# A change to a kernel

A Trainium2 kernel in raw Bass. Each change is traced through the code before it is run; then its result is given, and at the end why.

## The inputs

From the reference program:

~~~python
kernel_name = 'mk_decoder_preln_d1_seqx_r4_0ad0e3'
~~~

The reference program's inputs, by name, type and shape:

~~~text
x: float32 [8, 512, 256]
ctx_512: float32 [8, 512, 128]
L0_attn_W_qkv: float32 [768, 256]
L0_attn_b_qkv: float32 [768]
L0_attn_W_out: float32 [256, 256]
L0_attn_b_out: float32 [256]
L0_xattn_Wk: float32 [256, 256]
L0_xattn_bk: float32 [256]
L0_xattn_Wq: float32 [256, 256]
L0_xattn_bq: float32 [256]
L0_xattn_Wv: float32 [256, 256]
L0_xattn_bv: float32 [256]
L0_xattn_Wck: float32 [128, 256]
L0_xattn_bck: float32 [256]
L0_xattn_Wcq: float32 [256, 256]
L0_xattn_bcq: float32 [256]
L0_xattn_Wcv: float32 [128, 256]
L0_xattn_bcv: float32 [256]
L0_xattn_Wp: float32 [256, 256]
L0_xattn_bp: float32 [256]
L0_ffn_Wg: float32 [256, 16]
L0_ffn_w1: float32 [16, 256, 1024]
L0_ffn_w2: float32 [16, 1024, 256]
~~~

## The kernel

This version passes the check below. Parts that the changes do not touch are left out, as marked.

~~~python
from contextlib import ExitStack
import numpy as np
import concourse.bass as bass
from concourse import mybir
F32 = mybir.dt.float32
F16 = mybir.dt.float16
BF16 = mybir.dt.bfloat16
U32 = mybir.dt.uint32
ALU = mybir.AluOpType
ACT = mybir.ActivationFunctionType
AX_X = mybir.AxisListType.X
P = 128
NB, T, D, DC = 8, 512, 256, 128
H, HD = 16, 16
TT = T // P
FT = D // P
GH = 4
NG = H // GH
# ... lines 19 to 25 stand in the diff
STACK = 3 * HD
MROWS = STACK + 2
PAIRS = H // 2
S_BANKS = ((1, 2), (0, 1), (2, 0)) * 10 + ((1, 2), (1, 0))
WSCALE = 16.0
# ... lines 31 to 40 stand in the diff
def q_from(kind, kt):
    return kt * P if kind == "B" else 0
class Body:
    def __init__(self, kind, prev, nxt, nx2, n, dn=0, route=False):
# ... lines 45 to 60 stand in the diff
        return self.base[sem] + self.i * self.stride.get(sem, 0) + k if self.stride.get(sem, 0) \
            else self.base[sem] + k
    def batch(self, ahead=0):
        n = self.n + ahead
        if n < NB:
            return n + self.dn * self.i if self.dn else n
        b = (n - NB) // 2
        return b + (self.dn // 2) * self.i if self.dn else b
    def counts(self):
        c, run, prep, had = {}, self.kind is not None, self.nxt, self.prev is not None
        c["scores_q"] = c["max_done"] = (2 * (SLOTS - LEAD) if run else 0) + (2 * LEAD if prep else 0)
# ... lines 72 to 75 left out
        c["scores_k"] = c["exp_done"] = 2 * SLOTS if run else 0
# ... lines 77 to 80 left out
        c["recip_done"] = c["attn_mul"] = int(had)
        c["attn_hi"] = c["attn_out"] = FT if self.n == 24 else int(self.fin is not None)
        c["recip_stored"] = 16 * int(had)
# ... lines 84 to 95 stand in the diff
        for s in ("rope_in", "rope_cos", "rope_sin", "rope_out"):
            c[s] = rope
        c["swap_in_0"] = c["swap_in_1"] = 16 * rope if self.n >= 0 else 0
        for j in range(4):
            c[f"first_swap_{j}"] = 32 if self.n < 0 else 0
        c["hi_out"] = c["lo_out"] = 4 if self.nx2 else 0
        c["parts_stored"] = 128 if self.nx2 else 0
        c["stack_in"] = 16 * len(LOADS) if prep else 0
        c["v_out"] = 4 if prep else 0
        c["x_out"] = 2 if self.fin else 0
# ... lines 106 to 108 left out
        c["scattered"] = c["back_scattered"] = 16 * TT * rt
# ... lines 110 to 112 left out
    def av(self, t):
        kind = self.kind if t >= 3 else self.prev
        if not kind:
            return None
        half = (t + 1) % 2
        unit = (t - 3 - half) % SLOTS
        first = q_from(kind, unit % 8 // 2)
        q0, q1 = max(first, half * T // 2), (half + 1) * T // 2
        return (t < 3, unit, q0, q1, q0 == first) if q0 < q1 else None
    def av_count(self, t):
        return sum(self.av(i) is not None for i in range(t + 1))
# ... lines 124 to 143 stand in the diff
            return ("jobs_done" if self.n == -2 else "rope_in" if self.n < 0 else "negmax_rows" if self.kind else "route_dve"), 0
        _, name, j = self.jobs()[idx]
        if name == "proj" and self.n < 0:
            return "rope_in", 1
        if name == "proj":
            return ("rope_in" if self.nx2 == "A" else "lo_out"), j + 1
        if name == "negmax":
            return "negmax_rows", (j if j else 4) if self.kind else 1
        return {"xT": ("xT_lo", j + 1), "ctxT": ("ctxT_lo", 1), "zT": ("zT_out", j + 1), "v": ("v_out", 2 * j + 2),
                "out": ("x_out", j + 1), "logits": ("route_dve", 2),
                "count": ("route_dve", 12)}[name]
ROUTE_STEPS = 18
LOADS = [(qk, hh, rows, kept) for qk, halves in ((0, ((0, 0, 1), (1, 0, 2))), (1, ((0, 0, 2), (2, 1, 1))))
         for rows, kept in ((half[0], half[1:]) for half in halves) for hh in range(2)]
def plan():
    blocks = [
        (1, [Body(None, None, None, "A", -2)]),
        (1, [Body(None, None, "A", "A", -1)]),
        (1, [Body("A", None, "A", "A", 0)]),
        (1, [Body("A", "A", "A", "A", n) for n in range(1, 6)]),
# ... lines 164 to 173 left out
    for (_, (first,)), (_, (second,)) in (blocks[0:2],):
        first.ahead = second
# ... lines 176 to 197 left out
def need(eng, sem, value):
    if not isinstance(value, int) or value > 0:
        eng.wait_ge(sem, value)
def build(nc, a):
    blocks, total = plan()
    ctx = ExitStack()
    with ctx:
        def sb(name, shape, dt):
            return ctx.enter_context(nc.sbuf_tensor(name, shape, dt))
        def sem(name):
            return ctx.enter_context(nc.semaphore(name))
# ... lines 209 to 213 left out
        psK = ctx.enter_context(nc.psum_tensor("psK", [P, RING_K, T], F32))
        psO = ctx.enter_context(nc.psum_tensor("psO", [P, T], F32))
        psM = ctx.enter_context(nc.psum_tensor("psM", [P, T], F32))
        X = sb("X", [P, NB, TT * D], F32)
# ... lines 218 to 222 left out
        xn = sb("xn", [P, TT, D], F32)
        xT = sb("xT", [P, 2, FT, T], F16)
# ... lines 225 to 245 left out
        ctxT = shared[:, 1536:2048].bitcast(F16).rearrange("p (a t) -> p a t", a=2)
        zT = shared[:, 2048:3072].rearrange("p (f t) -> p f t", f=FT)
# ... lines 248 to 259 left out
        negmax = sb("negmax", [P, 2, S_UNITS // NG], F32)
        mrows = sb("mrows", [TT * GH, 2, P], F16)
        stats = sb("stats", [P, TT, 6], F32)
        lnt = sb("lnt", [P, 7, TT], F32)
        rstd = sb("rstd", [P, TT], F32)
# ... lines 265 to 301 left out
        later_x = [sem(f"x{n}_in") for n in range(2, NB)]
# ... lines 303 to 321 left out
        def product(out, left, right, ks):
            steps = [(k, x, y) for k in ks for x, y in products]
# ... lines 324 to 357 left out
        def _(sp):
# ... lines 359 to 363 left out
            for j, src in enumerate((a["L0_attn_b_out"], a["L0_xattn_bp"])):
                sp.dma_start(bias_o[:, j, :], src.rearrange("(o n) -> o n", o=1).to_broadcast([P, D])).then_inc(bias_in, 16)
            for j, src in enumerate((a["L0_attn_b_qkv"][2 * D:3 * D], a["L0_xattn_bv"], a["L0_xattn_bcv"])):
                sp.dma_start(bias_v[:, j, :], src.rearrange("(o n) -> o n", o=1).to_broadcast([P, D])).then_inc(bias_in, 16)
            def load_x(n):
                sp.dma_start(X[:, n, :].rearrange("p (t d) -> p t d", t=TT),
                             a["x"][n].rearrange("(t p) d -> p t d", p=P)).then_inc(later_x[n - 2], 16)
# ... lines 371 to 383 left out
            for b in stretches(sp, blocks):
                np_ = 1 - b.parity
                jobs = b.jobs()
                for t in range(SLOTS):
# ... lines 388 to 399 left out
                    if b.route and t == 14:
                        need(sp, s["x_out"], b.at("x_out", 2 if b.fin else 0))
                        gb = b.batch(-1) if b.kind is None else b.batch(-2)
                        sp.dma_start(a["out"][bass.ds(gb, 1)].rearrange("o (t p) d -> p (o t) d", p=P),
                                     X[:, bass.ds(gb, 1), :].rearrange("p o (t d) -> p (o t) d", t=TT)).then_inc(s["x_stored"], 16)
# ... lines 405 to 436 left out
                    if t == b.recip_slot and b.prev:
# ... lines 438 to 444 left out
                    if b.nxt and t in b.load_slots:
# ... lines 446 to 448 left out
                        for i in [i for i, slot in enumerate(b.load_slots) if slot == t]:
# ... lines 450 to 453 left out
                                         ).then_inc(s["stack_in"], 16)
                    for slot, name, j in jobs:
# ... lines 456 to 462 stand in the diff
                                             parts[:, qk, ft, half, :]).then_inc(s["parts_stored"], 16)
                    if 0 <= b.n <= 5 and t in FILL_SLOTS and 6 * b.n + FILL_SLOTS.index(t) < 33:
# ... lines 465 to 476 left out
            sp.wait_ge(s["scattered"], total["scattered"])
            def load_rows(e, c):
                sp.dma_start(rows_sb[c], rows_dram[bass.ds(e * CAP, CAP), :].rearrange("(s p) m -> p s m", p=P)
# ... lines 480 to 482 left out
            with sp.Fori(0, E // 2 - 1) as i:
                for c in range(2):
# ... lines 485 to 490 left out
                    sp.dma_start(w2_sb[c], a["L0_ffn_w2"][bass.ds(i * 2 + 2 + c, 1)].rearrange("o (k p) m -> p (o k) m", p=P)
# ... lines 492 to 496 left out
        def _(pe):
            def keep_warm(out, n):
                for _ in range(n):
                    nc.tensor.matmul(out, wo1[:, 0, 0, 0:P], wo1[:, 0, :, :], start=True, stop=True, skip_group_check=True)
            def keep_last(b, name, j):
                if (name, j) == ("out", 0):
                    pe.wait_ge(s["max_done"], total["max_done"])
                    for done, k, n in (("recip_done", 1, 6), ("recip_stored", 16, 12), ("recip_in", 16 * FT, 5), ("attn_mul", 1, 4),
                                       ("attn_sum", 1, 2)):
                        pe.wait_ge(s[done], b.at(done, k))
                        keep_warm(psS[:, 0, :], n)
                if (name, j) == ("zT", 0):
# ... lines 509 to 517 stand in the diff
                if b.n == -1:
                    pe.wait_ge(cst_set, 15)
                    pe.wait_ge(s["rope_in"], b.at("rope_in"))
# ... lines 521 to 525 left out
                for t in range(SLOTS):
                    av = b.av(t)
                    if av:
# ... lines 529 to 531 left out
                        if first:
                            need(pe, s["exp_done"], b.at("exp_done", 0 if prev else 2 * unit + 4))
                            if not prev and unit == 0:
                                pe.wait_ge(s["v_out"], b.at("v_out"))
                            if kt == 0:
                                need(pe, s["av_out"], b.at("av_out", int(b.prev is not None) + g))
# ... lines 538 to 542 left out
                    def maxima():
# ... lines 544 to 555 left out
                        banks = S_BANKS[u // 2]
                        for hh in range(2):
                            rows = slice(PART * hh, PART * hh + STACK)
                            mm = nc.tensor.matmul(psS[:, banks[hh], 0:n], stack_of(par, 0)[rows, hp, qt * P:(qt + 1) * P],
                                                  stack_of(par, 1)[rows, hp, 0:n], start=True, stop=kind != "B",
                                                  skip_group_check=kind == "B")
                            if kind != "B":
                                mm.then_inc(s["scores_q"], 1)
                        if kind == "B":
                            for hh in range(2):
                                rows = slice(PART * hh, PART * (hh + 1))
                                nc.tensor.matmul(psS[:, banks[hh], n - P:n], unit_a[rows, :], mask_q[rows, :], start=False,
                                                 stop=False, skip_group_check=True)
                            for hh in range(2):
                                rows = slice(PART * hh, PART * (hh + 1))
                                mm = nc.tensor.matmul(psS[:, banks[hh], n - PART:n], unit_b[rows, :], mask_q[rows, 0:PART],
                                                      start=False, stop=True, skip_group_check=True)
                                mm.then_inc(s["scores_q"], 1)
                    def exponents():
                        if not b.kind:
                            return
# ... lines 577 to 583 stand in the diff
                        hp = 2 * g + t % 2
                        for hh in range(2):
                            rows = slice(PART * hh, PART * hh + MROWS)
                            mm = nc.tensor.matmul(psK[:, banks[hh], q0:T], stack_of(b.parity, 1)[rows, hp, kt * P:(kt + 1) * P],
                                                  stack_of(b.parity, 0)[rows, hp, q0:T],
                                                  start=True, stop=b.kind != "B", skip_group_check=b.kind == "B")
                            if b.kind != "B":
                                mm.then_inc(s["scores_k"], 1)
                        if b.kind == "B":
                            for hh in range(2):
                                rows = slice(PART * hh, PART * (hh + 1))
                                nc.tensor.matmul(psK[:, banks[hh], q0:q0 + PART], unit_a[rows, :], mask_k[rows, PART:P], start=False,
                                                 stop=False, skip_group_check=True)
                            for hh in range(2):
                                rows = slice(PART * hh, PART * (hh + 1))
                                mm = nc.tensor.matmul(psK[:, banks[hh], q0:q0 + P], unit_b[rows, :], mask_k[rows, :], start=False,
                                                      stop=True, skip_group_check=True)
# ... lines 601 to 608 stand in the diff
                        if b.n == 24:
                            keep_last(b, name, j)
                        freed = b.freed(idx - 1)
                        if not (b.n < 0 and name == "proj" and j) and (b.n != 24 or (name, j) not in (("out", 1), ("zT", 1))):
                            need(pe, s[freed[0]], b.at(*freed))
# ... lines 614 to 621 stand in the diff
                            pe.wait_ge(s["ctx_in"], b.at("ctx_in", 16))
                            for tt in range(TT):
                                mm = nc.tensor.transpose(psM[:, tt * P:(tt + 1) * P], ctx_sb[:, tt, :], ident)
                        elif name == "proj":
                            ft, qk = j // 2, j % 2
                            if j == 0 and b.nx2 != "C":
                                pe.wait_ge(s["xT_lo"], b.at("xT_lo", 2))
                                if b.n < 0:
                                    pe.wait_ge(w_lo, 1)
                            if b.nx2 == "C" and qk == 1:
                                pe.wait_ge(s["ctxT_lo"], b.at("ctxT_lo", 1))
                                mm = product(psM[:, :], lambda x, k: wc[:, 0, x, ft * P:(ft + 1) * P],
                                             lambda y, k: ctxT[:, y, :], range(1))
                            else:
                                def w(x, k):
                                    if b.nx2 == "A":
                                        return wqkv[:, x, k, qk * D + ft * P:qk * D + (ft + 1) * P]
                                    return wx[:, 3 if b.nx2 == "C" else qk, x, k, ft * P:(ft + 1) * P]
                                mm = product(bank, w, lambda y, k: xT[:, y, k, :], range(FT))
                        elif name == "v":
                            for i in range(2):
                                tt = 2 * j + i
                                out = psM[:, i * D:(i + 1) * D]
                                if b.nxt == "C":
                                    mm = product(out, lambda x, k: ctxT[:, x, tt * P:(tt + 1) * P], lambda y, k: wc[:, 1, y, :],
                                                 range(1))
                                    continue
                                mm = product(out, lambda x, k: xT[:, x, k, tt * P:(tt + 1) * P],
                                             lambda y, k: wqkv[:, y, k, 2 * D:3 * D] if b.nxt == "A" else wx[:, 2, y, k, :],
                                             range(FT))
# ... lines 652 to 658 stand in the diff
                            w = wo1 if b.fin == "A" else wp
                            for i in range(2):
                                tt = 2 * j + i
                                mm = product(bank[:, i * D:(i + 1) * D], lambda x, k: attn[:, x, k, tt * P:(tt + 1) * P],
                                             lambda y, k: w[:, y, k, :], range(FT))
                        elif name == "logits":
                            pe.wait_ge(s["zT_out"], b.at("zT_out", 2))
                            pe.wait_ge(w_in, 16 * 9)
                            for tt in range(TT):
                                for k in range(FT):
                                    mm = nc.tensor.matmul(psM[:, tt * E:(tt + 1) * E], zT[:, k, tt * P:(tt + 1) * P],
                                                          wg[:, k, :], start=k == 0, stop=k == FT - 1)
                        elif name == "count":
                            pe.wait_ge(s["onehot_out"], b.at("onehot_out", 1))
                            for tt in range(TT + 1):
                                for o in range(min(tt + 1, TT)):
                                    w = tri if o == tt else ones_bf[:, :]
# ... lines 676 to 683 stand in the diff
                        pe.wait_ge(s["scattered"], total["scattered"])
                        keep_warm(psS[:, 0, :], 8)
            pe.wait_ge(s["route_dve"], total["route_dve"])
# ... lines 687 to 733 left out
        def _(act):
# ... lines 735 to 743 left out
            for b in stretches(act, blocks):
# ... lines 745 to 748 left out
                for t in range(SLOTS):
# ... lines 750 to 759 left out
                    elif b.fin and t == b.attn_slot:
                        act.wait_ge(*((s["attn_mul"], b.at("attn_mul", 1)) if b.fin == "A" else
# ... lines 762 to 782 left out
                    if b.kind:
# ... lines 784 to 786 left out
                        for i in range(2):
                            act.wait_ge(s["scores_k"], b.at("scores_k", 2 * t + i + 1))
                            nc.scalar.activation(probs[:, t % P_RING, i, q0:T], psK[:, S_BANKS[t][i], q0:T], ACT.Exp,
                                                 scale=SM_SCALE / (1 if b.kind == "A" else WSCALE ** 2)
                                                 ).then_inc(s["exp_done"], 1)
                    for idx, (slot, name, j) in enumerate(jobs):
                        if slot == t and name in ("xT", "zT", "ctxT", "proj", "negmax"):
                            act.wait_ge(s["jobs_done"], b.at("jobs_done", idx + 1))
                            if name == "xT":
                                need(act, s["v_out"], b.at("v_out"))
                                nc.scalar.copy(xT[:, 0, j, :], psM[:, :]).then_inc(s["xT_out"], 1)
                            elif name == "zT":
                                nc.scalar.copy(zT[:, j, :], job_bank(b, name, j)).then_inc(s["zT_out"], 1)
                            elif name == "ctxT":
                                nc.scalar.copy(ctxT[:, 0, :], psM[:, :]).then_inc(s["ctxT_out"], 1)
# ... lines 802 to 818 left out
                        if name == "proj" and b.nx2 == "A" and t == slot + (5 if b.n < 0 else 7):
                            act.wait_ge(s["rope_out"], b.at("rope_out", j + 1))
# ... lines 821 to 836 left out
            def step(e, c, loaded, ahead=True):
# ... lines 838 to 849 left out
            step(1, 1, 32)
            with act.Fori(0, E // 2 - 2) as i:
                step(i * 2 + 2, 0, i * 16 + 32)
                step(i * 2 + 3, 1, i * 16 + 48)
            step(E - 2, 0, 16 * (E // 2))
            step(E - 1, 1, 0, ahead=False)
        @block.vector
        def _(dve):
# ... lines 858 to 860 left out
            def expert_lo(e, c, which):
                src, dst, hi, out = ((w1_sb[c], w1_parts[c], w1_hi, w1_lo), (w2_sb[c], w2_parts[c], w2_hi, w2_lo))[which]
                dve.wait_ge(hi, e + 1)
                nc.vector.scalar_tensor_tensor(out=dst[:, 1, :, :], in0=src, scalar=WSCALE, in1=dst[:, 0, :, :],
                                               op0=ALU.mult, op1=ALU.subtract).then_inc(out, 1)
            def split_low(high, low, k):
# ... lines 867 to 878 stand in the diff
                    nc.vector.tensor_tensor(lnt[:, 1, :], mean_e, mean_o, ALU.subtract)
                    nc.vector.tensor_tensor(lnt[:, 2, :], ss_e, ss_o, ALU.add).then_inc(s["ln_step"], 1)
                    dve.wait_ge(s["ln_step"], b.at("ln_step", 3 * k - 2))
                    nc.vector.tensor_tensor(lnt[:, 3, :], lnt[:, 1, :], lnt[:, 1, :], ALU.mult).then_inc(s["ln_step"], 1)
                    nc.vector.tensor_scalar(lnt[:, 5, :], lnt[:, 0, :], 0.5, None, ALU.mult)
                    dve.wait_ge(s["ln_step"], b.at("ln_step", 3 * k - 1))
                    nc.vector.scalar_tensor_tensor(out=lnt[:, 4, :], in0=lnt[:, 3, :], scalar=D / 4.0, in1=lnt[:, 2, :],
                                                   op0=ALU.mult, op1=ALU.add).then_inc(s["ln_step"], 1)
# ... lines 887 to 907 stand in the diff
                    for j in range(2):
                        later, u, k = s_unit(b, t, j)
                        kind = has_s(b, later)
# ... lines 911 to 914 left out
                        n = (u % 8 // 2 + 1) * P if kind == "B" else T
# ... lines 916 to 918 left out
                        nc.vector.tensor_reduce(negmax[:, g % 2, at:at + 1], psS[:, S_BANKS[u // 2][j], 0:n], AX_X, ALU.max,
                                                negate=True).then_inc(s["max_done"], 1)
                    if t == b.recip_slot and b.prev:
# ... lines 922 to 925 left out
                    if b.n == 24 and t == 5:
# ... lines 927 to 929 left out
                        for ft in range(FT):
                            o = nc.vector.tensor_tensor(recipB[:, ft, :], packed[:, ft, :], recipB[:, ft, :], ALU.mult)
# ... lines 932 to 936 left out
                        for ft in range(FT):
                            dve.wait_ge(s["attn_hi"], b.at("attn_hi", ft + 1))
                            nc.vector.tensor_tensor(attn[:, 1, ft, :], recipB[:, ft, :], attn[:, 0, ft, :], ALU.subtract
# ... lines 940 to 942 left out
                    if ln and t in b.ln_steps and b.n != -1:
                        if b.nx2 == "A" and t == b.ln_steps[0]:
                            if b.n < 0:
# ... lines 946 to 958 stand in the diff
                        lo, hi = slice(0, PART), slice(PART, P)
                        neg = consts[:, P:2 * P]
                        nc.vector.tensor_copy(unit_a[lo, :], ident[lo, :]).then_inc(cst_set, 1)
# ... lines 962 to 973 left out
                    if b.n == -1 and t == 17:
                        nc.vector.tensor_scalar(bias_qk[:, 2:6, :], bias_qk[:, 2:6, :], WSCALE, None, ALU.mult)
# ... lines 976 to 984 left out
                    for slot, name, j in jobs:
                        if name == "proj" and b.n == -2 and t == slot + 2:
# ... lines 987 to 990 left out
                            nc.vector.tensor_tensor(rs_, rs_, rope_cs[:, 1, :], ALU.mult).then_inc(s["rope_sin"], 1)
                            dve.wait_ge(s["rope_cos"], b.at("rope_cos", j + 1))
                            dve.wait_ge(s["rope_sin"], b.at("rope_sin", j + 1))
                            nc.vector.tensor_tensor(rs_, rs_, rc, ALU.add).then_inc(s["rope_out"], 1)
                        if name == "proj" and b.n == -2 and t == slot + 5:
                            dve.wait_ge(s["hi_out"], b.at("hi_out", j + 1))
# ... lines 997 to 1003 stand in the diff
                        if name == "proj" and b.nx2 != "A":
                            ft, qk = j // 2, j % 2
                            dve.wait_ge(s["hi_out"], b.at("hi_out", j + 1))
                            nc.vector.scalar_tensor_tensor(
                                out=parts[:, qk, ft, 1, :], in0=psM[:, :],
                                scalar=bias_qk[:, 2 * "ABC".index(b.nx2) + qk, ft:ft + 1], in1=parts[:, qk, ft, 0, :],
                                op0=ALU.add, op1=ALU.subtract).then_inc(s["lo_out"], 1)
                        elif name == "negmax":
                            k = j if b.kind and j else (4 if b.kind else 1)
                            dve.wait_ge(s["negmax_hi"], b.at("negmax_hi", k))
                            nc.vector.scalar_tensor_tensor(out=mrows[:, 1, :], in0=psM[0:TT * GH, 0:P], scalar=1.0 / MSCALE,
                                                           in1=mrows[:, 0, :], op0=ALU.mult, op1=ALU.subtract
                                                           ).then_inc(s["negmax_rows"], 1)
                        elif name == "xT":
                            dve.wait_ge(s["xT_out"], b.at("xT_out", j + 1))
                            nc.vector.tensor_tensor(xT[:, 1, j, :], psM[:, :], xT[:, 0, j, :], ALU.subtract).then_inc(s["xT_lo"], 1)
                        elif name == "ctxT":
                            dve.wait_ge(s["ctxT_out"], b.at("ctxT_out", 1))
                            nc.vector.tensor_tensor(ctxT[:, 1, :], psM[:, :], ctxT[:, 0, :], ALU.subtract).then_inc(s["ctxT_lo"], 1)
                        elif name == "v":
                            dve.wait_ge(s["jobs_done"], done)
                            for i in range(2):
                                tt = 2 * j + i
                                nc.vector.scalar_tensor_tensor(
                                    out=V[:, np_, tt, :].rearrange("p (h c) -> p h c", h=PAIRS)[:, :, HD:3 * HD],
                                    in0=psM[:, i * D:(i + 1) * D].rearrange("p (h c) -> p h c", h=PAIRS), scalar=1.0 / WSCALE,
                                    in1=bias_v[:, "ABC".index(b.nxt), :].rearrange("p (h c) -> p h c", h=PAIRS),
                                    op0=ALU.mult, op1=ALU.add).then_inc(s["v_out"], 1)
                        elif name == "out":
                            dve.wait_ge(s["jobs_done"], done)
                            need(dve, s["x_bias"], b.at("x_bias", 0))
                            xs = X[:, bass.ds(b.batch(-1), 1), 2 * j * D:2 * (j + 1) * D].rearrange("p o d -> p (o d)")
                            nc.vector.scalar_tensor_tensor(out=xs, in0=job_bank(b, name, j), scalar=1.0 / WSCALE, in1=xs,
# ... lines 1037 to 1046 stand in the diff
                        def wide(j):
                            return rt[:, j, :].rearrange("p (t e) -> p t e", e=E)
                        def over(j):
                            return rs[:, j, :, None].to_broadcast([P, TT, E])
                        gb = b.batch(-1) if b.kind is None else b.batch(-2)
                        idx = [i for i, job in enumerate(jobs) if job[1] == "logits"][0]
                        if t == b.chain_slots[0]:
                            dve.wait_ge(s["jobs_done"], b.at("jobs_done", idx + 1))
                            logits = psM[:, 0:TT * E].rearrange("p (t e) -> p t e", e=E)
                            chain(nc.vector.tensor_reduce(rs[:, 0, :], logits, AX_X, ALU.max), 1)
                            chain(nc.vector.tensor_tensor(wide(0), logits, over(0), ALU.subtract), 2)
                        if t == b.chain_slots[1]:
# ... lines 1059 to 1061 left out
                            chain(nc.vector.tensor_tensor(wide(2), wide(1), over(2), ALU.mult), 5)
                            chain(nc.vector.tensor_reduce(rs[:, 3, :], wide(2), AX_X, ALU.max), 6)
                        if t == b.chain_slots[2]:
# ... lines 1065 to 1089 left out
            def rows_low(e, c):
                dve.wait_ge(rows_hi, e + 1)
                nc.vector.tensor_tensor(rowsT[c][:, 1, :, :], psR[c].rearrange("p (m s) -> p m s", m=FT), rowsT[c][:, 0, :, :],
                                        ALU.subtract).then_inc(rows_lo, 1)
            def relu_low(e, c, split=False):
                for f2 in range(FF // 2):
# ... lines 1096 to 1098 left out
                    nc.vector.scalar_tensor_tensor(out=hT[c][:, 1, 2 * f2:2 * f2 + 2, :], in0=psH[f2].rearrange("p (f s) -> p f s", f=2),
                                                   scalar=0.0, in1=hT[c][:, 0, 2 * f2:2 * f2 + 2, :],
                                                   op0=ALU.max, op1=ALU.subtract).then_inc(hid_lo, 1)
# ... lines 1102 to 1111 left out
            def step(e, c, loaded, put):
# ... lines 1113 to 1119 left out
            step(1, 1, 16, 0)
            step(2, 0, 16, 0)
            with dve.Fori(0, E // 2 - 2) as i:
                step(i * 2 + 3, 1, i * 16 + 32, i * 32 + 32)
                step(i * 2 + 4, 0, i * 16 + 32, i * 32 + 32)
# ... lines 1125 to 1128 left out
        def _(pool):
# ... lines 1130 to 1133 left out
                nc.gpsimd.memset(mconst.bitcast(F32), pair).then_inc(spare_set, 1)
            def rstd_of(b, k):
                need(pool, s["ln_var"], b.at("ln_var", k))
# ... lines 1137 to 1155 stand in the diff
                    if t == b.norm_slot and b.prev and b.kind:
                        pool.wait_ge(s["recip_in"], b.at("recip_in", 16 * FT))
                        pool.wait_ge(s["packed_0"], b.at("packed_0"))
                        pool.wait_ge(s["packed_1"], b.at("packed_1", PACKED))
                        nc.gpsimd.tensor_tensor(attn_b if b.prev == "B" else recipB[:, :, :], packed[:, :, :],
                                                recipB[:, :, :], ALU.mult).then_inc(s["attn_mul"], 1)
                        if b.prev == "C":
# ... lines 1163 to 1169 stand in the diff
                    for slot, name, j in jobs:
                        if name == "proj" and b.n == -2 and t == slot + 1:
                            pool.wait_ge(s["rope_in"], b.at("rope_in", j + 1))
                            need(pool, s["rope_out"], b.at("rope_out", j - 1))
                            nc.gpsimd.tensor_tensor(rope_bufs(b, j)[2], rope_bufs(b, j)[0], rope_cs[:, 0, :], ALU.mult
                                                    ).then_inc(s["rope_cos"], 1)
                        if name == "proj" and b.nx2 == "A" and b.n > -2:
                            rx, rs_, rc = rope_bufs(b, j)
                            if j == 0 and t == slot + 1 and b.n == -1:
                                pool.wait_ge(s["lo_out"], b.at("lo_out"))
                            if t == slot + 1:
                                pool.wait_ge(s["rope_in"], b.at("rope_in", j + 1))
                                if j > 1 or b.n < 0:
                                    need(pool, s["rope_out"], b.at("rope_out", j - 1))
                                nc.gpsimd.tensor_tensor(rc, rx, rope_cs[:, 0, :], ALU.mult
# ... lines 1185 to 1187 left out
                                nc.gpsimd.tensor_tensor(rs_, rs_, rope_cs[:, 1, :], ALU.mult
                                                        ).then_inc(s["rope_sin"], 1)
                                pool.wait_ge(s["rope_sin"], b.at("rope_sin", j + 1))
                                nc.gpsimd.tensor_tensor(rs_, rs_, rc, ALU.add
                                                        ).then_inc(s["rope_out"], 1)
                            if t == slot + (5 if b.n < 0 else 7):
# ... lines 1194 to 1200 stand in the diff
                        need(pool, s["x_out"], b.at("x_out", 2 if b.fin else 0))
                        gb = b.batch(-1) if b.kind is None else b.batch(-2)
                        nc.gpsimd.tensor_copy(back[:, :, 0:D], X[:, bass.ds(gb, 1), :].rearrange("p o (t d) -> p (o t) d", t=TT)
                                              ).then_inc(s["back_set"], 1)
                    if b.route and t == b.scatter_slots[0]:
                        pool.wait_ge(s["index_out"], b.at("index_out", 1))
                        nc.gpsimd.tensor_tensor(back[:, :, D], rs[:, 3, :], gate_scale[:, :], ALU.mult).then_inc(s["gate_set"], 1)
                        pool.wait_ge(rows_zero, 16 * 33)
                        pool.wait_ge(s["gate_set"], b.at("gate_set", 1))
                    if b.route:
                        for part in [i for i, slot in enumerate(b.scatter_slots) if slot == t]:
                            if b.kind:
                                pool.wait_ge(s["av_done"], b.at("av_done", b.av_count(t)))
                            tt = part % TT
                            to, rows, done = ((rows_dram, xn, s["scattered"]) if part < TT else
                                              (back_dram, back, s["back_scattered"]))
                            nc.gpsimd.indirect_dma_start(
                                out=to[:, :], out_offset=bass.IndirectOffsetOnAxis(ap=scatter_to[:, tt:tt + 1], axis=0),
                                in_=rows[:, tt, :], in_offset=None, bounds_check=E * CAP - 1, oob_is_err=False
# ... lines 1220 to 1239 left out
def _constants():
# ... lines 1241 to 1244 left out
    before = (i[:, None] < i[None, :]).astype(np.float32)
# ... lines 1246 to 1248 left out
    half = HD // 2
# ... lines 1250 to 1277 left out
~~~

## The check

Each version is built for the chip and then run in the instruction-level simulator with its race detector on. The run must end, and the outputs must be finite and agree with the reference within bounds. A version can fail by a data race, a semaphore race, a deadlock, NaN or inf, wrong values, a read of memory that it has not written, or a refusal by the build. The simulator fills memory that was never written with NaN and refuses most reads of bytes that still belong to an earlier tile. The race detector takes semaphore waits and drains, with what follows from them, as order. Queue order serves between TensorE's matmuls and transposes, except in the row-tile case below; on another engine it does not order a compute instruction's write after an earlier compute instruction's read, whatever the distance. It also counts as data races, when nothing orders them, two engines on one PSUM bank and 32-partition quadrant, reads included; two matmuls from different row tiles of one tiling mode into one bank and quadrant; and two Pool instructions in which different Q7 cores both read or both write the same 16 partitions, the cores being counted from each operand's start partition. A wait on an engine's compute instruction covers its earlier compute instructions. Most reads of SBUF or PSUM bytes last written under another tensor's name are refused, padding included.

## Change 1, to the kernel above

~~~diff
--- before.py
+++ after.py
@@ -19,7 +19,7 @@
 SLOTS = NG * TT * 2
 S_UNITS = H * TT
 RING_S = RING_K = 3
-LEAD = 12
+LEAD = 14
 E, CAP, F = 16, NB * T // 16, 1024
 FF = F // P
 PART = 64
@@ -31,10 +31,9 @@
 MSCALE = 1024.0
 SM_SCALE = HD ** -0.5
 P_RING = 4
+STORE_BEHIND = 2
 FILL_SLOTS = (17, 18, 22, 25, 30, 31)
 PACKED = 16 * 2 * FT
-WARM_JOB = {"A": {5: 2, 7: 2}, "C": {25: 2}}
-WARM_END = {"AA": {6: 2}, "AB": {6: 2, 7: 2}, "BB": {6: 2, 7: 2, 30: 2}, "C": {12: 3, 15: 2}}
 NO_ROW = 65536
 NEG = -1e30
 LN_EPS = 1e-5
@@ -45,16 +44,19 @@
         self.kind, self.prev, self.nxt, self.nx2, self.route = kind, prev, nxt, nx2, route
         self.parity = n % 2
         self.fin = prev if prev in ("A", "C") else None
-        self.attn_slot = 16 if kind else 7
+        self.attn_slot = {"A": 15, "B": 18, "C": 16, None: 7}[kind]
+        self.attn_low = {"A": 19, "B": 19, "C": 17, None: 8}[kind]
         self.scatter_slots = (27, 27, 28, 28, 29, 30, 31, 31) if kind else (28,) * 8
-        self.ln_steps = (2, 4, 5, 6) if kind else (2, 3, 4, 5)
-        self.route_steps = (11, 14, 16, 17) if kind else (12, 13, 14, 15)
-        self.chain_slots = (22, 23, 24, 25, 26) if kind else (22, 23, 23, 25, 25)
-        self.recip_slot, self.norm_slot = (7, 9) if kind else (5, 6)
-        self.load_slots = ((2, 3, 6, 7, 8, 9, 10, 11) if nxt == "A" else (1, 2, 3, 6, 7, 8, 9, 10)) if kind else (2, 2, 3, 3, 4, 4, 5, 5)
-        self.warm_job = WARM_JOB.get(kind, {})
-        self.warm_end = WARM_END.get(kind if route else (kind or "") + (nx2 or ""), {})
-        self.warm_rows = {16: 3} if kind == "B" else {0: 3}
+        self.own_ln = nx2 in ("A", "B") and not 1 <= n <= 6
+        self.next_ln = 0 <= n <= 5
+        self.ln_steps = {"A": (2, 4, 4, 5, 6), "B": (2, 8, 8, 9, 10)}.get(kind, (2, 3, 3, 4, 5))
+        self.next_steps = (14, 18, 26, 28, 29)
+        self.bias_slot = self.ln_steps[4] + 1
+        self.route_steps = (2, 8, 8, 12, 13) if kind else (12, 13, 13, 14, 15)
+        self.chain_slots = (22, 23, 24, 26, 27) if kind else (22, 23, 23, 25, 25)
+        self.recip_slot, self.norm_slot = {"A": (7, 9), "B": (7, 12), "C": (6, 9), None: (5, 6)}[kind]
+        self.load_slots = ((2, 3, 4, 5, 6, 8, 13, 14) if nxt == "A" else (1, 2, 3, 4, 5, 6, 13, 14)) if kind else (2, 2, 3, 3, 4, 4, 5, 5)
+        self.same_slot = ("v", "xT") if kind == "B" else ("v",)
         self.n, self.dn, self.ahead = n, dn, None
         self.base, self.stride, self.i = {}, {}, 0
     def at(self, sem, k=0):
@@ -84,12 +86,12 @@
         c["recip_in"] = 16 * FT * int(had)
         c["attn_sum"] = FT if self.n == 24 else int(self.prev == "C")
         c["jobs_done"] = len(self.jobs())
-        ln = int(self.nx2 in ("A", "B"))
+        ln = int(self.own_ln) + int(self.next_ln)
         rt = int(self.route)
         c["bn_done"] = c["ln_var"] = c["ln_rstd"] = c["ln_out"] = ln + rt
         c["ln_step"] = 3 * (ln + rt)
-        c["x_bias"] = ln
-        c["xT_out"] = c["xT_lo"] = 2 * ln
+        c["x_bias"] = int(self.nx2 in ("A", "B"))
+        c["xT_out"] = c["xT_lo"] = 2 * c["x_bias"]
         c["ctx_in"] = 16 * int(self.nx2 == "C")
         c["ctxT_out"] = c["ctxT_lo"] = int(self.nx2 == "C")
         rope = 4 * int(self.nx2 == "A")
@@ -124,20 +126,22 @@
     def jobs(self):
         out = []
         if self.nxt:
-            out += [(0 if self.kind else 2, "v", 0), (2 if self.kind else 4, "v", 1), (29, "negmax", 0)]
+            second = 3 if self.kind == "C" else 2
+            out += [(0 if self.kind else 2, "v", 0), (second if self.kind else 4, "v", 1)]
+            out += [({"A": 28, "B": 28, "C": 28, None: 27}[self.kind], "negmax", 0)]
         if self.kind:
-            out += [(5, "negmax", 1), (13, "negmax", 2), (21, "negmax", 3)]
+            out += [(4, "negmax", 1), (12, "negmax", 2), (21 if self.kind == "C" else 20, "negmax", 3)]
         if self.nx2 == "A":
-            out += [(6 if self.n < 0 else 7, "xT", 0), (7 if self.n < 0 else 9, "xT", 1)]
-            out += [(9 + 2 * j if self.n < 0 else 11 + 4 * j, "proj", j) for j in range(4)]
+            out += [(6, "xT", 0), (7 if self.n < 0 else 8, "xT", 1)]
+            out += [((9, 11, 13, 15) if self.n < 0 else (10, 14, 18, 23))[j:j + 1] + ("proj", j) for j in range(4)]
         if self.nx2 == "B":
-            out += [(8, "xT", 0), (10, "xT", 1), (14, "proj", 0), (16, "proj", 1), (18, "proj", 2), (22, "proj", 3)]
+            out += [(11, "xT", 0), (13, "xT", 1), (14, "proj", 0), (17, "proj", 1), (18, "proj", 2), (22, "proj", 3)]
         if self.nx2 == "C":
-            out += [(7, "ctxT", 0), (9, "proj", 0), (11, "proj", 1), (14, "proj", 2), (17, "proj", 3)]
+            out += [(9, "ctxT", 0), (13, "proj", 0), (15, "proj", 1), (17, "proj", 2), (18, "proj", 3)]
         if self.fin:
-            out += [(25 if self.nx2 == "A" else 24, "out", 0), (28, "out", 1)] if self.kind else [(8, "out", 0), (9, "out", 1)]
+            out += [(26 if self.kind == "A" else 25, "out", 0), (30, "out", 1)] if self.kind else [(8, "out", 0), (9, "out", 1)]
         if self.route:
-            out += [(19, "zT", 0), (20, "zT", 1), (22, "logits", 0), (25, "count", 0)]
+            out += [(19, "zT", 0), (20, "zT", 1), (22, "logits", 0), (26 if self.kind else 25, "count", 0)]
         return sorted(out, key=lambda j: j[0])
     def freed(self, idx):
         if idx < 0:
@@ -456,7 +460,7 @@
                         if name != "proj":
                             continue
                         ft, qk = j // 2, j % 2
-                        if t == (slot + 7 if b.n < 0 else (22, 25, 30, 31)[j] if b.nx2 == "A" else slot + 2):
+                        if t == (slot + 7 if b.n < 0 else (20, 22, 26, 31)[j] if b.nx2 == "A" else slot + STORE_BEHIND):
                             sp.wait_ge(s["lo_out"], b.at("lo_out", j + 1))
                             for half in range(2):
                                 sp.dma_start(parts_dram[b.parity, qk, ft, 1 - half if qk else half].rearrange("d (h t) -> h d t", h=PAIRS),
@@ -509,9 +513,6 @@
                     for done, k, n in (("x_out", 2, 6), ("ln_var", 1, 4), ("ln_rstd", 1, 7)):
                         pe.wait_ge(s[done], b.at(done, k))
                         keep_warm(psS[:, 0, :], n)
-            def spare_bank(b, t):
-                need(pe, s["exp_done"], b.at("exp_done", 2 * t))
-                return psK[:, 3 - sum(S_BANKS[t]), :]
             pe.wait_ge(cst_in, 16)
             for b in stretches(pe, blocks):
                 np_ = 1 - b.parity
@@ -577,7 +578,6 @@
                         g, kt, w = t // 8, t % 8 // 2, 2 * t
                         banks = S_BANKS[t]
                         need(pe, s["exp_done"], b.at("exp_done", w - 1))
-                        keep_warm(psK[:, banks[0], :], b.warm_rows.get(t, 0))
                         if t % 8 == 0:
                             pe.wait_ge(s[f"negmax_in_{g % 2}"], b.at(f"negmax_in_{g % 2}", (0, 32, 32, 64)[g]))
                         q0 = q_from(b.kind, kt)
@@ -601,8 +601,6 @@
                                 mm.then_inc(s["scores_k"], 1)
                     maxima()
                     exponents()
-                    if t in b.warm_job:
-                        keep_warm(spare_bank(b, t), b.warm_job[t])
                     for idx, (slot, name, j) in enumerate(jobs):
                         if slot != t:
                             continue
@@ -614,8 +612,8 @@
                         bank = job_bank(b, name, j)
                         if name == "xT" or name == "zT":
                             route = name == "zT"
-                            ln_no = int(b.nx2 in ("A", "B")) + 1 if route else 1
-                            pe.wait_ge(s["ln_out"], b.at("ln_out", ln_no))
+                            ln_no = int(b.own_ln) + int(route)
+                            need(pe, s["ln_out"], b.at("ln_out", ln_no))
                             for tt in range(TT):
                                 mm = nc.tensor.transpose(bank[:, tt * P:(tt + 1) * P], xn[:, tt, j * P:(j + 1) * P], ident)
                         elif name == "ctxT":
@@ -652,7 +650,7 @@
                         elif name == "negmax":
                             k = j if b.kind and j else (4 if b.kind else 1)
                             g = j if b.kind else 0
-                            pe.wait_ge(s["max_done"], b.at("max_done", 2 * (8 * ((j or 4) - 1) + 4) if b.kind else 16))
+                            pe.wait_ge(s["max_done"], b.at("max_done", 2 * (8 * ((j or 4) - 1) + 16 - LEAD) if b.kind else 16))
                             mm = nc.tensor.transpose(psM[0:TT * GH, 0:P], negmax[:, g % 2, :], ident)
                         elif name == "out":
                             pe.wait_ge(s["attn_out"], b.at("attn_out", FT if b.n == 24 else 1))
@@ -676,8 +674,6 @@
                                     mm = nc.tensor.matmul(psM[:, tt * E:(tt + 1) * E], w, onehot[:, o * E:(o + 1) * E],
                                                           start=o == 0, stop=o == min(tt, TT - 1))
                         mm.then_inc(s["jobs_done"], 1)
-                    if t in b.warm_end:
-                        keep_warm(spare_bank(b, t), b.warm_end[t])
                     if b.n == 24 and t == SLOTS - 1:
                         pe.wait_ge(s["index_out"], b.at("index_out", 1))
                         keep_warm(psS[:, 0, :], 20)
@@ -867,12 +863,15 @@
                 dve.wait_ge(w_hi, k)
                 nc.vector.scalar_tensor_tensor(out=low[0], in0=low[1], scalar=WSCALE, in1=high[0],
                                                op0=ALU.mult, op1=ALU.subtract).then_inc(w_lo, 1)
-            def layernorm(b, batch, t, steps, k):
-                if t in steps[0:2]:
-                    for tt in (0, 1) if t == steps[0] else (2, 3):
-                        o = nc.vector.bn_stats(stats[:, tt, :], X[:, bass.ds(batch, 1), tt * D:(tt + 1) * D].rearrange("p o d -> p (o d)"))
-                if t == steps[1]:
-                    o.then_inc(s["bn_done"], 1)
+            def layernorm(b, batch, t, steps, k, transposed):
+                for half in range(2):
+                    if t == steps[half]:
+                        for tt in (2 * half, 2 * half + 1):
+                            o = nc.vector.bn_stats(stats[:, tt, :],
+                                                   X[:, bass.ds(batch, 1), tt * D:(tt + 1) * D].rearrange("p o d -> p (o d)"))
+                        if half:
+                            o.then_inc(s["bn_done"], 1)
+                if t == steps[2]:
                     need(dve, s["bn_done"], b.at("bn_done", k))
                     mean_e, ss_e, mean_o, ss_o = (stats[:, :, c] for c in (1, 2, 4, 5))
                     nc.vector.tensor_tensor(lnt[:, 0, :], mean_e, mean_o, ALU.add)
@@ -887,21 +886,22 @@
                     dve.wait_ge(s["ln_step"], b.at("ln_step", 3 * k))
                     nc.vector.tensor_scalar(lnt[:, 6, :], lnt[:, 4, :], 1.0 / D, LN_EPS, ALU.mult, ALU.add
                                             ).then_inc(s["ln_var"], 1)
-                if t in steps[2:4]:
-                    dve.wait_ge(s["ln_rstd"], b.at("ln_rstd", k))
-                    need(dve, s["scattered"], b.at("scattered"))
-                    need(dve, s["xT_out"], b.at("xT_out", 2 * (k - 1)))
-                    for tt in (0, 1) if t == steps[2] else (2, 3):
-                        o = nc.vector.tensor_scalar(xn[:, tt, :], X[:, bass.ds(batch, 1), tt * D:(tt + 1) * D].rearrange("p o d -> p (o d)"),
-                                                    lnt[:, 5, tt:tt + 1], rstd[:, tt:tt + 1], ALU.subtract, ALU.mult)
-                if t == steps[3]:
-                    o.then_inc(s["ln_out"], 1)
+                for half in range(2):
+                    if t == steps[3 + half]:
+                        dve.wait_ge(s["ln_rstd"], b.at("ln_rstd", k))
+                        need(dve, s["scattered"], b.at("scattered"))
+                        need(dve, s["xT_out"], b.at("xT_out", transposed))
+                        for tt in (2 * half, 2 * half + 1):
+                            o = nc.vector.tensor_scalar(xn[:, tt, :], X[:, bass.ds(batch, 1), tt * D:(tt + 1) * D].rearrange("p o d -> p (o d)"),
+                                                        lnt[:, 5, tt:tt + 1], rstd[:, tt:tt + 1], ALU.subtract, ALU.mult)
+                        if half:
+                            o.then_inc(s["ln_out"], 1)
             for b in stretches(dve, blocks):
                 np_ = 1 - b.parity
                 jobs = b.jobs()
-                ln = int(b.nx2 in ("A", "B"))
+                ln = int(b.own_ln)
                 for t in range(SLOTS):
-                    if b.nx2 == "B" and t == b.ln_steps[0]:
+                    if ln and b.nx2 == "B" and t == b.ln_steps[0] or b.n == 5 and t == b.next_steps[0]:
                         need(dve, s["x_out"], b.at("x_out"))
                     if b.route and t == b.route_steps[0]:
                         need(dve, s["x_out"], b.at("x_out", 2 if b.fin else 0))
@@ -946,13 +946,19 @@
                                 dve.wait_ge(x0_in, 16)
                             else:
                                 dve.wait_ge(later_x[b.n], 16)
-                        layernorm(b, b.batch(2), t, b.ln_steps, 1)
+                        layernorm(b, b.batch(2), t, b.ln_steps, 1, 0)
+                    if b.next_ln and t in b.next_steps:
+                        if t == b.next_steps[0] and b.n < 5:
+                            dve.wait_ge(later_x[b.n + 1], 16)
+                        if t == b.next_steps[3]:
+                            dve.wait_ge(s["rope_out"], b.at("rope_out", 4))
+                        layernorm(b, b.batch(3), t, b.next_steps, ln + 1, 2)
                     if b.n == -2 and t == 7:
                         split_low(*to_split[0], 1)
                     if b.n == -2 and t == 8:
                         dve.wait_ge(x1_in, 16)
-                        for step in b.ahead.ln_steps:
-                            layernorm(b.ahead, b.ahead.batch(2), step, b.ahead.ln_steps, 1)
+                        for step in sorted(set(b.ahead.ln_steps)):
+                            layernorm(b.ahead, b.ahead.batch(2), step, b.ahead.ln_steps, 1, 0)
                         dve.wait_ge(cst_in, 16)
                         nc.vector.tensor_copy(ident_h[:, :], ident).then_inc(cst_set, 1)
                         nc.vector.tensor_copy(tri, consts[:, 3 * P:4 * P]).then_inc(cst_set, 1)
@@ -997,7 +1003,7 @@
                             nc.vector.tensor_tensor(parts[:, j % 2, j // 2, 1, :], rope_bufs(b, j)[1], parts[:, j % 2, j // 2, 0, :],
                                                     ALU.subtract).then_inc(s["lo_out"], 1)
                     for idx, (slot, name, j) in enumerate(jobs):
-                        behind = int(b.kind is not None and name in ("proj", "xT", "ctxT", "v"))
+                        behind = int(b.kind is not None and name in ("proj", "xT", "ctxT", "v") and name not in b.same_slot)
                         if slot + behind != t:
                             continue
                         done = b.at("jobs_done", idx + 1)
@@ -1037,10 +1043,10 @@
                                                            op0=ALU.mult, op1=ALU.add).then_inc(s["x_out"], 1)
                             if b.n == 24:
                                 dve.wait_ge(s["x_out"], b.at("x_out", j + 1))
-                                layernorm(b, b.batch(-1), b.route_steps[j], b.route_steps, 1)
+                                layernorm(b, b.batch(-1), b.route_steps[j], b.route_steps, 1, 0)
                     if b.route:
                         if b.kind or t > 13:
-                            layernorm(b, b.batch(-1) if b.kind is None else b.batch(-2), t, b.route_steps, ln + 1)
+                            layernorm(b, b.batch(-1) if b.kind is None else b.batch(-2), t, b.route_steps, ln + 1, 0)
                         def chain(ins, k):
                             ins.then_inc(s["route_dve"], 1)
                             dve.wait_ge(s["route_dve"], b.at("route_dve", k))
@@ -1137,19 +1143,21 @@
                 nc.gpsimd.tensor_tensor(rstd[:, :], lnt[:, 6, :], minus_half[:, :], ALU.pow).then_inc(s["ln_rstd"], 1)
             for b in stretches(pool, blocks):
                 jobs = b.jobs()
-                ln = int(b.nx2 in ("A", "B"))
+                ln = int(b.own_ln)
                 for t in range(SLOTS):
-                    if ln and t == b.ln_steps[1] and b.n != -1:
+                    if ln and t == b.ln_steps[2] and b.n != -1:
                         rstd_of(b, 1)
-                    if b.n == -2 and t == b.ln_steps[1]:
+                    if b.next_ln and t == b.next_steps[2]:
+                        rstd_of(b, ln + 1)
+                    if b.n == -2 and t == b.ln_steps[2]:
                         constants()
                     if b.n == -2 and t == 8:
                         rstd_of(b.ahead, 1)
                         pool.wait_ge(wqkv_in, 16 * 7)
-                    if ln and t == b.ln_steps[3] + 1:
+                    if b.nx2 in ("A", "B") and t == b.bias_slot:
                         if b.n == -2:
                             pool.wait_ge(bias_in, 16 * 5)
-                        need(pool, s["ln_out"], b.at("ln_out", 1))
+                        need(pool, s["ln_out"], b.at("ln_out", ln))
                         xs = X[:, bass.ds(b.batch(2), 1), :].rearrange("p o (t d) -> p (o t) d", t=TT)
                         bo = bias_o[:, 0 if b.nx2 == "A" else 1, None, :].to_broadcast([P, TT, D])
                         nc.gpsimd.tensor_tensor(xs, xs, bo, ALU.add).then_inc(s["x_bias"], 1)
@@ -1163,7 +1171,7 @@
                             pool.wait_ge(s["attn_mul"], b.at("attn_mul", 1))
                             nc.gpsimd.tensor_tensor(recipB[:, :, :], attn_b, recipB[:, :, :], ALU.add
                                                     ).then_inc(s["attn_sum"], 1)
-                    if b.fin and b.kind and t == b.attn_slot + 1:
+                    if b.fin and b.kind and t == b.attn_low:
                         pool.wait_ge(s["attn_hi"], b.at("attn_hi", 1))
                         nc.gpsimd.tensor_tensor(attn[:, 1, :, :], recipB[:, :, :], attn[:, 0, :, :], ALU.subtract
                                                 ).then_inc(s["attn_out"], 1)
@@ -1194,7 +1202,7 @@
                                 pool.wait_ge(s["hi_out"], b.at("hi_out", j + 1))
                                 nc.gpsimd.tensor_tensor(parts[:, j % 2, j // 2, 1, :], rs_, parts[:, j % 2, j // 2, 0, :],
                                                         ALU.subtract).then_inc(s["lo_out"], 1)
-                    if b.route and t == b.route_steps[1]:
+                    if b.route and t == b.route_steps[2]:
                         rstd_of(b, ln + 1)
                     if b.route and t == 15:
                         need(pool, s["back_scattered"], b.at("back_scattered"))
~~~

### Trace

1. Hunks in diff order.
 - `LEAD` goes from 12 to 14, which moves the split of `scores_q`/`max_done` between a body and its successor. The `WARM_*` tables go and `STORE_BEHIND` arrives.
 - `Body` gets per-kind slots, `own_ln`, `next_ln`, five-entry `ln_steps`, `next_steps`, `attn_low`, `same_slot`.
 - `counts`: layernorm semaphores follow `own_ln + next_ln`; `x_bias` and `xT` still follow `nx2`.
 - `jobs`: new slots for psM users.
 - SP: store slots of `parts`.
 - PE: warm matmuls removed, `ln_no`, the `negmax` threshold.
 - DVE: `layernorm` split in five, next-batch call into `xn`, `behind` changed.
 - Pool: `rstd_of`, bias and low-part slots.

2. `LEAD`. A body counts 2*(32-14)=36 `max_done` for its own kind and 28 for the next. Group j (1 to 3) ends at pair 8(j+1)-1, so this body must have done 8(j+1)-14 = 8(j-1)+2 pairs, which is `8*(j-1)+16-LEAD`. For j=0, 8*3+2=26 pairs = 18 own plus 8 next. At one pair a slot the groups finish at slots 1, 9, 17 and 25; the transposes are at 4, 12, 20 or 21, and 28. With kind None the wait of 16 is 8 pairs of 14. Counts agree. The body of `s_unit` is left out.

3. Does a two-slot negmax buffer get overwritten early? Group 2 starts at slot 2 over group 0 (consumed at 28 of the previous body), group 3 at 10 over group 1 (4), next group 0 at 18 over group 2 (12), next group 1 at 26 over group 3 (20 or 21). DVE itself consumes each transpose before it reaches those slots, by waiting `negmax_hi`. No cycle follows.

4. Removed warm matmuls. Does a needed wait leave with `spare_bank`? Exponents keep `need(pe, s["exp_done"], b.at("exp_done", w - 1))`. At t=31 bank 1 was last unit 60, and 61 are waited for; at t=0, bank 1 was unit 62, and base-1 gives 63. The psK ring stands on its own wait.

5. Layernorm counts. n=0 has `own_ln` and `next_ln`, k=1 then k=2, counts 2 and `ln_step` 6. n=1..5 have k=1 only, through `ln + 1`. n=6 has none of its own; body 5 made its batch: `batch(3)` is 8, hence 0, and X[0] was finished in body 1, within the base of `x_out`. From n=8 `own_ln` returns. `later_x[b.n + 1]` for batch n+3 is index (n+3)-2; n=4 gives 5, the last of six. `xT` in body 3 waits `ln_out` at k=0, the base that includes body 2. Bias uses `b.at("ln_out", ln)`, so no X is biased before its statistics or normalisation.

6. Duplicate steps. (2,8,8,9,10): half 0 at 2, half 1 and `bn_done` at 8, then the statistics at 8. Pool's `rstd_of` uses index 2, also 8. For n=24 the out jobs call steps 12 and 13; 13 does half 1 and the statistics, and 14 and 15 come from `t > 13`. The ahead body iterates `sorted(set(...))`, so 3 runs once. No increment doubles.

7. `xn` reuse. Are the normalised rows written at 28/29 while old rows are read? `transposed=2` makes DVE wait for both `xT_out` of that body, after slots 6 and 8. The next body's transposes wait `ln_out`. Is `lnt[:, 5]` rewritten at 26 under a reader? Its previous readers raised `ln_out`, PE waited for that before `xT`, and DVE waited `xT_out` at 7 and 9. `stats` reads are covered by the `ln_step` waits, since a wait covers earlier instructions.

8. The new line `dve.wait_ge(s["rope_out"], b.at("rope_out", 4))` suggests that rope buffers share bytes with `xn`. `rx` and `rc` are last used before `rope_out`; `rs_` is read by Pool at slot 30, after DVE's writes. If `rs_` lay in `xn` this would race, but `rope_bufs` is left out and the printed line fits `rx` or `rc`. Could the wait deadlock? Proj 3 is at 23, Pool multiplies at 24, `rope_out` follows, and Pool's printed waits on DVE before then (slot 7, `ln_out`; in body 0 also slot 4, `ln_var`) are met earlier. SP's swap slots are not printed.

9. `behind` 0 for `v`. `V[:, np_]` belongs to the previous kind, whose last AV products run at t=0..2. At t=0 the unit is 28 (key tile 2), at 1 and 2 it is 30 (key tile 3). Job v0 writes tiles 0 and 1; their last reads, unit 26, ran at t=30 of the earlier body, and `jobs_done` from the later PE job covers them. v1 sits at slot 2 (3 for C) after the AV of that slot. The overlap closes.

10. psM order. Kind A: v 0, 2, negmax 4, xT 6, 8, proj 10, negmax 12, proj 14, 18, negmax 20, proj 23, out 26, negmax 28, out 30. Kind C: proj 17 and 18, zT 19, 20, negmax 21, logits 22, count 26. Proj 3 at 18 waits `lo_out` 3, produced by DVE at 17+1=18 after maxima that PE issued before its jobs; zT 0 then waits `lo_out` 4 from DVE slot 19. Kind B: `xT` 13 handled at 13, proj 14. Body 6: `xT` 13 handled at 14 by DVE, PE proj at 14 waits and DVE needs nothing later. Count 26 is read by the chain slot 26. The slice `(...)[j:j + 1] + ("proj", j)` yields a three-tuple.

11. Rope buffers alternate: job 0's low part is at 17 and job 2 starts at 18; job 1's at 21 and job 3 at 23. Stores 20, 22, 26, 31 follow lows 17, 21, 25, 30. Attention: A multiplies at 9, high at 15, low at 19, out at 26; B 12, 18, 19, 25. One doubt: the ACT high part is an `elif`, so an unseen first condition true at 15 or 18 would skip it; those lines are left out.

12. Tail of the route. Pool scatters at 27 after `index_out`, the last chain slot being 27; `xn` in the next body waits `scattered`. Load slots end at 14, ahead of the next body's first scores at 18.

13. No printed line yields a fault. The riskiest new access is the `xn` write at slots 28/29, closed by `xT_out` with 2 and by the `rope_out` wait. The remaining risk is unseen aliasing and the ACT branch. The forecast is a pass.

Verdict before the run: it passes the check (chance of passing: 73 in 100).

### Result

The version passed the check.

## Why change 1 passed

A near version deadlocked:

~~~text
DeadlockException: Deadlock detected!
simulate(): machine quiescent with 31 timeline(s) still parked — deadlock:
  core 0 I-14514: parked on SemWait { wait: SyncWait { sync_type: semaphore, id: 101, ant_name: Some("max_done"), wait_mode: sem_ge_imm, wait_value: Some(1540), wait_reg: None }, receive_overhead_ns: 29 }
  core 0 I-19979: parked on SemWait { wait: SyncWait { sync_type: semaphore, id: 119, ant_name: Some("jobs_done"), wait_mode: sem_ge_imm, wait_value: Some(336), wait_reg: None }, receive_overhead_ns: 4 }
[cut]
~~~

From that version to this one:

~~~diff
--- before.py
+++ after.py
@@ -651,5 +651,5 @@
                             k = j if b.kind and j else (4 if b.kind else 1)
                             g = j if b.kind else 0
-                            pe.wait_ge(s["max_done"], b.at("max_done", 2 * (8 * ((j or 4) - 1) + 4) if b.kind else 16))
+                            pe.wait_ge(s["max_done"], b.at("max_done", 2 * (8 * ((j or 4) - 1) + 16 - LEAD) if b.kind else 16))
                             mm = nc.tensor.transpose(psM[0:TT * GH, 0:P], negmax[:, g % 2, :], ident)
                         elif name == "out":
~~~

The easiest place to break was the `max_done` wait that PE makes before each `negmax` transpose. With `LEAD` raised to 14, a body does `2 * (SLOTS - LEAD)` = 36 reductions of its own kind, and 28 more only when `nxt` exists. Group j is complete after 8(j+1) - 14 = 8(j-1) + 2 own pairs, which `2 * (8 * ((j or 4) - 1) + 16 - LEAD)` states: 4, 20 and 36 for j = 1, 2, 3.

The near version kept `+ 4`, true for `LEAD` 12. For j = 3 it asks 40. Where a next body follows, the lead reductions supply the extra four, so the wait is only late. In the last body with a kind, nothing follows and the count stops at 36.

The message fits: 24 bodies of 64 give 1536 increments, the last body's base is 23 * 64 + 28 = 1500, and 1500 + 40 = 1540, the value parked on. The printed line asks 1536 exactly. The `plan()` lines for that body are left out, so its missing `nxt` is inferred from these numbers. The `jobs_done` 336 waiter is likely downstream of this stuck job; the message is cut. The rule, that a wait must not exceed the increments ever made, comes from the code's counts and the message.

The trace in hindsight. The forecast was right. Step 2 decided it: it re-derived 8(j-1)+2 and matched it to `16-LEAD`. It did not test the last body, where 36 is both the demand and the whole supply, and step 13 put the riskiest access at the `xn` write instead. Step 2 left `s_unit` unseen, step 8 guessed at `rope_bufs`, step 11 at rope buffer alternation and the ACT `elif`. The pass settles, for the simulator, the doubts of steps 8 and 11; nothing about the chip follows.

To carry over. When a constant that sets how far work runs ahead changes, recompute every wait threshold that hard-codes its value, and compare each with the total increments in the last body, where no successor adds any.
